# A one-layer vision transformer with windowed attention and gated expert attention

A Trainium2 kernel in raw Bass, and a series of changes to it. Each change is traced through the code, then its result is given.

`vit_tower` embeds 16 images of 36 tokens in two groups of eight, then runs six attention head pairs per group, two layer norms per group and a gated feed-forward branch built from attention-like experts. The float32 operands of the embedding and the projections are split into high and low float32r parts, so that `tensor` sums several matmuls per product. `tensor`, `scalar` and `vector` walk the same software pipeline over `LINE` and `STEPS`: `tensor` multiplies into PSUM, `scalar` copies and exponentiates, and `vector` does softmax, residuals and gating. Outside that pipeline `gpsimd` forms low weight parts and `sync` moves data. Projections rotate through three `proj` banks, and `plan` records for each use the semaphore count that frees its bank. All cross-engine order comes from explicit semaphore counts, and several large weight and input buffers are reused as views once their first contents are finished with.

## The inputs

The reference program's inputs, by name, type and shape:

~~~text
x: float32 [16, 3, 96, 96]
L0_tok_Wp: float32 [192, 768]
L0_tok_bp: float32 [192]
L0_attn_w_qkv: float32 [192, 2304]
L0_attn_w_out: float32 [768, 192]
L0_attn_b_out: float32 [192]
L0_ffn_Wqk: float32 [192, 384]
L0_ffn_bqk: float32 [384]
L0_ffn_Wv: float32 [3, 192, 64]
L0_ffn_bv: float32 [3, 64]
L0_ffn_conv_w: float32 [64, 1, 3]
L0_ffn_conv_b: float32 [64]
L0_ffn_glob: float32 [4, 64]
L0_ffn_pos_bias: float32 [64, 64]
L0_ffn_Wg1: float32 [192, 32]
L0_ffn_bg1: float32 [32]
L0_ffn_Wg2: float32 [32, 3]
L0_ffn_bg2: float32 [3]
L0_ffn_Wp: float32 [192, 192]
L0_ffn_bp: float32 [192]
~~~

## The kernel

This version passes the check below.

~~~python
from contextlib import ExitStack
import concourse.bass as bass
from concourse import mybir
F32 = mybir.dt.float32
F32R = mybir.dt.float32r
BF16 = mybir.dt.bfloat16
ALU = mybir.AluOpType
ACT = mybir.ActivationFunctionType
AX = mybir.AxisListType
IMAGES, TOK, SLOT = 16, 36, 64
GROUPS, GI = 2, 8
GT = GI * TOK
TILES = GI // 2
DIM, NCH = 192, 2
DUP = 256
PATCH, PK = 768, 6
PAIRS, HD = 6, 64
SCALE = 0.125
WINDOW_SIDE = 32
NEG = -1.0e30
C_IDENT, C_CAUSAL, C_OUTSIDE, C_EPS, C_MEAN = 0, 128, 164, 165, 166
C_END = C_MEAN + 128
B_TOK, B_OUT, B_FFN, B_QK, B_CONVW, B_CONVB, B_G1 = 0, 2, 4, 6, 10, 13, 14
B_END = 15
F_GATE = 512
F_VAL = F_GATE + 128
F_PROJ = F_VAL + DIM
F_END = F_PROJ + DUP
TOK_PIECES = [slice(0, 2), slice(2, 4), slice(4, 6)]
X_PIECES = [(0, ks) for ks in TOK_PIECES] + [(1, slice(0, 3)), (1, slice(3, 6))]
ATTN = [("attn", g, p) for g in range(GROUPS) for p in range(PAIRS)]
LINE = ATTN + [("ffn", 0, 0), ("ffn", 0, 1), None, None, None, ("ffn", 1, 0), ("ffn", 1, 1)]
QK_RING = 3
STEPS = {
    0: [("v", 0, 0), ("v", 0, 1)], 1: [("v", 0, 2), ("v", 0, 3)],
    4: [("v", 1, 0), ("v", 1, 1)], 5: [("v", 1, 2), ("v", 1, 3)],
    8: [("out", 0)], 9: [("mean", 0)], 10: [("var", 0)], 11: [("gate", 0), ("fv", 0)],
    14: [("out", 1)], 15: [("mean", 1)], 16: [("out2", 0), ("var", 1), ("mean2", 0)],
    17: [("gate", 1), ("fv", 1)], 18: [("var2", 0)], 21: [("out2", 1)], 22: [("mean2", 1)], 23: [("var2", 1)],
}
ITERATIONS = 24
SEQ = {}
for _i, _e in enumerate(LINE):
    if _e is not None:
        SEQ[_i] = len(SEQ)
ENTRY_OF = {LINE[_i]: _s for _i, _s in SEQ.items()}
entries = [LINE[_i] for _i in SEQ]
def vit_tower(nc, x_t, tok_w, w_qk, w_v, w_out, f_w, f_g2, f_bv, pos_bias, biases, consts, bf_consts, out_t):
    with ExitStack() as ctx:
        def sb(name, shape, dt=F32):
            return ctx.enter_context(nc.sbuf_tensor(name, shape, dt))
        def sem(name):
            return ctx.enter_context(nc.semaphore(name))
        x_f = sb("x_f", [128, GROUPS, PK, GT])
        x_hi = sb("x_hi", [128, GROUPS, PK, GT], F32R)
        x_lo = sb("x_lo", [128, GROUPS, PK, GT], F32R)
        tw_f = sb("tw_f", [128, PK, DUP])
        tw_hi = sb("tw_hi", [128, PK, DUP], F32R)
        tw_lo = sb("tw_lo", [128, PK, DUP], F32R)
        wqk_f = sb("wqk_f", [128, PAIRS, NCH, 256])
        wqk_hi = sb("wqk_hi", [128, PAIRS, NCH, 256], F32R)
        wqk_lo = sb("wqk_lo", [128, PAIRS, 256], F32R)
        wv_f = sb("wv_f", [128, NCH, PATCH])
        wv_hi = sb("wv_hi", [128, NCH, PATCH], F32R)
        wv_lo = sb("wv_lo", [128, PATCH], F32R)
        wo_f = sb("wo_f", [128, PAIRS, DUP])
        wo_hi = sb("wo_hi", [128, PAIRS, DUP], F32R)
        wo_lo = sb("wo_lo", [128, PAIRS, DUP], F32R)
        ffn_f = sb("ffn_f", [128, NCH, F_END])
        ffn_hi = sb("ffn_hi", [128, NCH, F_END], F32R)
        ffn_lo = sb("ffn_lo", [128, F_END], F32R)
        fg2_w = sb("fg2_w", [33, 3])
        bv_all = sb("bv_all", [128, DIM])
        bias = sb("bias", [128, B_END])
        const = sb("const", [128, C_END])
        bfc = sb("bfc", [128, 128 + 2 * TOK], BF16)
        posb = sb("posb", [128, TOK])
        posmask = sb("posmask", [128, TOK])
        ident = const[:, C_IDENT:C_IDENT + 128]
        outside = const[:, C_OUTSIDE:C_OUTSIDE + 1]
        eps = const[:, C_EPS:C_EPS + 1]
        mean_w = const[:, C_MEAN:C_MEAN + 128]
        ident_bf = bfc[:, 0:128]
        band_bf = bfc[:, 128:128 + TOK]
        causal_bf = bfc[:, 128 + TOK:128 + 2 * TOK]
        h_f = sb("h_f", [128, NCH, GROUPS, GT])
        h_hi = sb("h_hi", [128, NCH, IMAGES, SLOT], F32R)
        h_lo = sb("h_lo", [128, NCH, IMAGES, SLOT], F32R)
        n_seq = len(SEQ)
        q_t = sb("q_t", [128, QK_RING, GT])
        k_t = sb("k_t", [128, QK_RING, GT])
        qc_t = sb("qc_t", [HD, 2, GT])
        v_t = [sb("v_t", [128, TILES, PATCH])[:],
               x_f[:].rearrange("p g k t -> p (g k t)")[:, 0:TILES * PATCH].rearrange("p (j d) -> p j d", d=PATCH)]
        fv_t = wv_f[:].rearrange("p c (j d) -> p (c j) d", d=DIM)
        d_t = sb("d_t", [128, 2, GI, TOK])
        e_t = sb("e_t", [128, 2, GI, TOK])
        p_t = sb("p_t", [128, 2, GI, SLOT])
        pt_t = sb("pt_t", [128, 2, TILES, 2, 2, TOK])
        mx_t = sb("mx_t", [128, n_seq, 2, GI])
        z_t = sb("z_t", [128, n_seq, GI])
        sm_t = sb("sm_t", [128, n_seq, 3, GI])
        o_hi = x_hi
        o_lo = x_lo
        y_hi, y_lo = (t[:].rearrange("p k d -> p (k d)")[:, 0:GROUPS * 2 * GT].rearrange(
            "p (g c t) -> p g c t", g=GROUPS, c=2) for t in (tw_hi, tw_lo))
        r_t, c_t, sq_t, ln_t = (
            wqk_f[:].rearrange("p a c d -> p (a c d)")[:, n * NCH * GT:(n + 1) * NCH * GT].rearrange(
                "p (c t) -> p c t", c=NCH) for n in range(4))
        g1_t = sb("g1_t", [33, GI, 2, SLOT])
        n_ln, n_gm = 4 * NCH * GT, GROUPS * 8 * GI * 3
        gate_room = wqk_f[:].rearrange("p a c d -> p (a c d)")[:, n_ln:n_ln + n_gm + GROUPS * 8 * GI]
        gm = gate_room[:, 0:n_gm].rearrange("p (g z i e) -> p g z i e", g=GROUPS, z=8, e=3)
        gs = gate_room[:, n_gm:].rearrange("p (g z i) -> p g z i", g=GROUPS, z=8)
        wgt = sb("wgt", [128, GROUPS, 2, GI])
        out_s = tw_f[:].rearrange("p k d -> p (k d)")[:, 0:GROUPS * NCH * GT].rearrange(
            "p (g c t) -> p g c t", g=GROUPS, c=NCH)
        proj = [ctx.enter_context(nc.psum_tensor(f"proj{i}", [128, 512], F32)) for i in range(3)]
        score = [ctx.enter_context(nc.psum_tensor(f"score{i}", [128, 512], F32)) for i in range(2)]
        trans = ctx.enter_context(nc.psum_tensor("trans", [128, TILES, 2, SLOT], F32))
        outp = [ctx.enter_context(nc.psum_tensor(f"outp{i}", [128, 512], F32)) for i in range(2)]
        embed_bank = [[proj[0], proj[1]], [score[0], score[1]]]
        ld_const, ld_wv, ld_wo, ld_ffn, ld_small = (sem(s) for s in ("ld_const", "ld_wv", "ld_wo", "ld_ffn", "ld_small"))
        ld_x = [sem(f"ld_x{n}") for n in range(len(X_PIECES))]
        ld_tok = [sem(f"ld_tok{n}") for n in range(len(TOK_PIECES))]
        ld_qk = [sem(f"ld_qk{p}") for p in range(PAIRS // 2)]
        ld_bias = sem("ld_bias")
        st_out = sem("st_out")
        zeroed = sem("zeroed")
        tok_hi, tok_lo, x_hi_s, x_lo_s = (sem(s) for s in ("tok_hi", "tok_lo", "x_hi_s", "x_lo_s"))
        qk_hi, qk_lo, wv_hi_s, wv_lo_s, wo_hi_s, wo_lo_s = (
            sem(s) for s in ("qk_hi", "qk_lo", "wv_hi_s", "wv_lo_s", "wo_hi_s", "wo_lo_s"))
        posmask_s = sem("posmask_s")
        ffn_hi_s, ffn_lo_s, h1_hi_s, h1_lo_s = (sem(s) for s in ("ffn_hi_s", "ffn_lo_s", "h1_hi_s", "h1_lo_s"))
        embedded = sem("embedded")
        h_hi_s, h_f_s, h_lo_s = (sem(s) for s in ("h_hi_s", "h_f_s", "h_lo_s"))
        projected = sem("projected")
        scored = sem("scored")
        transposed = sem("transposed")
        attended = sem("attended")
        q_s, k_s = sem("q_s"), sem("k_s")
        v_s = sem("v_s")
        shifted, exped, zeroed_key, normed, pt_a, pt_d = (
            sem(s) for s in ("shifted", "exped", "outside_exped", "normed", "pt_a", "pt_d"))
        o_hi_s, o_lo_s = sem("o_hi_s"), sem("o_lo_s")
        res_s, cen_s, sq_s, rstd_s, h1_s = (sem(s) for s in ("res_s", "cen_s", "sq_s", "rstd_s", "h1_s"))
        g1_s, gate_exp, gate_exp2, gated, conv_s, fv_s = (
            sem(s) for s in ("g1_s", "gate_exp", "gate_exp2", "gated", "conv_s", "fv_s"))
        gate_d, gate_g, logit_s = sem("gate_d"), sem("gate_g"), sem("logit_s")
        outs = sem("outs")
        dve_chain, act_chain = sem("dve_chain"), sem("act_chain")
        uses, freed_by = {}, []
        def plan(kind, key, freed):
            uses[(kind, key)] = len(freed_by)
            freed_by.append(freed)
        n_res = n_stat = n_v = 0
        for i in range(ITERATIONS):
            if i in SEQ:
                plan("q", SEQ[i], (q_s, SEQ[i] + 1))
                plan("k", SEQ[i], (k_s, SEQ[i] + 1))
            for step in STEPS.get(i, ()):
                kind, g = step[0], step[1]
                if kind == "v":
                    n_v += 1
                    plan("v", (g, step[2], 0), (v_s, 2 * n_v - 1))
                    plan("v", (g, step[2], 1), (v_s, 2 * n_v))
                elif kind in ("out", "out2"):
                    for m in range(NCH):
                        n_res += 1
                        plan(kind, (g, m), (res_s, n_res))
                elif kind in ("mean", "mean2"):
                    plan(kind, g, (cen_s, len([u for u in uses if u[0] in ("mean", "mean2")]) + 1))
                elif kind in ("var", "var2"):
                    n_stat += 1
                    plan(kind, g, (act_chain, None))
                elif kind == "gate":
                    plan("g1", g, (g1_s, 2 * g + 2))
                elif kind == "fv":
                    plan("fv", (g, 0), (fv_s, 2 * g + 1))
                    plan("fv", (g, 1), (fv_s, 2 * g + 2))
                    plan("lg", g, (logit_s, g + 1))
        ln_order = [(s[0], s[1]) for i in range(ITERATIONS) for s in STEPS.get(i, ()) if s[0] in ("var", "var2")]
        ln_index = {s: n for n, s in enumerate(ln_order)}
        for (kind, key), n in list(uses.items()):
            if kind in ("var", "var2"):
                freed_by[n] = (rstd_s, ln_index[(kind, key)] + 1)
        norm_of = {("out", 0): ("var", 0), ("out", 1): ("var", 1), ("out2", 0): ("var2", 0), ("out2", 1): ("var2", 1)}
        def bank(kind, key):
            return proj[uses[(kind, key)] % 3]
        def hcols(t, g, c, rows=128):
            return t[0:rows, c, GI * g:GI * g + GI, 0:TOK]
        def by_image(ap):
            return ap.rearrange("p (i t) -> p i t", t=TOK)
        ZEROED = 6
        block = ctx.enter_context(nc.Block())
        @block.sync
        def _(sp):
            for n, ks in enumerate(TOK_PIECES):
                sp.dma_start(tw_f[:, ks], tok_w[:, ks]).then_inc(ld_tok[n], 16)
                sp.dma_start(x_f[:, 0, ks], x_t[:, 0, ks]).then_inc(ld_x[n], 16)
            for n, (g, ks) in enumerate(X_PIECES):
                if g:
                    sp.dma_start(x_f[:, g, ks], x_t[:, g, ks]).then_inc(ld_x[n], 16)
            sp.dma_start(bias[:], biases).then_inc(ld_bias, 16)
            for n in range(PAIRS // 2):
                sp.dma_start(wqk_f[:, 2 * n:2 * n + 2], w_qk[:, 2 * n:2 * n + 2]).then_inc(ld_qk[n], 16)
                if n == 0:
                    sp.dma_start(wv_f[:], w_v).then_inc(ld_wv, 16)
                    sp.dma_start(bfc[:], bf_consts).then_inc(ld_const, 16)
                    sp.dma_start(const[:], consts).then_inc(ld_const, 16)
            sp.dma_start(wo_f[:], w_out).then_inc(ld_wo, 16)
            sp.dma_start(ffn_f[:], f_w).then_inc(ld_ffn, 16)
            sp.dma_start(fg2_w[:], f_g2).then_inc(ld_small, 16)
            sp.dma_start(bv_all[:], f_bv).then_inc(ld_small, 16)
            sp.dma_start(posb[:], pos_bias).then_inc(ld_small, 16)
            for n, g in enumerate((0, 1)):
                sp.wait_ge(outs, n + 1)
                cols = slice(g * GT, (g + 1) * GT)
                sp.dma_start(out_t[0:128, cols], out_s[:, g, 0]).then_inc(st_out, 16)
                sp.dma_start(out_t[128:DIM, cols], out_s[0:64, g, 1]).then_inc(st_out, 16)
            sp.wait_ge(st_out, 32 * GROUPS)
        @block.gpsimd
        def _(pool):
            for t in (h_hi, h_lo, p_t, pt_t, g1_t):
                pool.memset(t[:].bitcast(F32), 0.0).then_inc(zeroed, 1)
            pool.wait_ge(zeroed, 5)
            pool.memset(g1_t[32:33], 1.0).then_inc(zeroed, 1)
            pool.wait_ge(zeroed, 6)
            def lo_part(lo, hi, raw, done, before):
                nc.gpsimd.tensor_tensor(lo, raw[:, 0], hi[:, 0].bitcast(F32), ALU.subtract).then_inc(done, 1)
                pool.wait_ge(done, before + 1)
                nc.gpsimd.tensor_tensor(hi[64:128, 1], raw[64:128, 1], hi[64:128, 1].bitcast(F32),
                                        ALU.subtract).then_inc(done, 1)
                pool.wait_ge(done, before + 2)
            for p in range(PAIRS):
                pool.wait_ge(qk_hi, p // 2 + 1)
                lo_part(wqk_lo[:, p], wqk_hi[:, p], wqk_f[:, p], qk_lo, 2 * p)
            pool.wait_ge(wo_hi_s, 1)
            nc.gpsimd.tensor_tensor(wo_lo[:], wo_f[:], wo_hi[:].bitcast(F32), ALU.subtract).then_inc(wo_lo_s, 1)
            pool.wait_ge(wo_lo_s, 1)
            pool.wait_ge(ffn_hi_s, 1)
            lo_part(ffn_lo[:], ffn_hi[:], ffn_f[:], ffn_lo_s, 0)
        @block.scalar
        def _(act):
            act.preload_act_table_set("natural_log_exp_and_others")
            for n, (g, ks) in enumerate(X_PIECES):
                if g == 0:
                    act.wait_ge(ld_tok[n], 16)
                    nc.scalar.activation(tw_hi[:, ks], tw_f[:, ks], ACT.Copy).then_inc(tok_hi, 1)
                act.wait_ge(ld_x[n], 16)
                nc.scalar.activation(x_hi[:, g, ks], x_f[:, g, ks], ACT.Copy).then_inc(x_hi_s, 1)
            def raw_hi(n):
                act.wait_ge(ld_qk[n], 16)
                nc.scalar.activation(wqk_hi[:, 2 * n:2 * n + 2], wqk_f[:, 2 * n:2 * n + 2],
                                     ACT.Copy).then_inc(qk_hi, 1)
            raw_hi(0)
            act.wait_ge(ld_wv, 16)
            nc.scalar.activation(wv_hi[:], wv_f[:], ACT.Copy).then_inc(wv_hi_s, 1)
            act.wait_ge(ld_bias, 16)
            act.wait_ge(zeroed, ZEROED)
            for n, (g, m) in enumerate((g, m) for g in range(GROUPS) for m in range(NCH)):
                act.wait_ge(embedded, n + 1)
                nc.scalar.activation(hcols(h_hi, g, m), by_image(embed_bank[g][m][:, 0:GT]), ACT.Identity,
                                     bias=bias[:, B_TOK + m:B_TOK + m + 1]).then_inc(h_hi_s, 1)
            def copy_q_k(n):
                kind, g, p = entries[n]
                if n >= QK_RING:
                    act.wait_ge(scored, n - QK_RING + 1)
                for which, (dst, name, done) in enumerate(((q_t, "q", q_s), (k_t, "k", k_s))):
                    act.wait_ge(projected, uses[(name, n)] + 1)
                    b = bank(name, n)[:, 0:GT]
                    if kind == "attn":
                        nc.scalar.activation(dst[:, n % QK_RING], b, ACT.Copy).then_inc(done, 1)
                    else:
                        col = B_QK + 2 * p + which
                        nc.scalar.activation(dst[:, n % QK_RING], b, ACT.Identity, bias=bias[:, col:col + 1]).then_inc(done, 1)
            def exp_scores(n):
                if n >= 2:
                    act.wait_ge(normed, n - 1)
                act.wait_ge(shifted, n + 1)
                nc.scalar.activation(e_t[:, n % 2], d_t[:, n % 2], ACT.Exp, scale=SCALE).then_inc(exped, 1)
                if entries[n][0] == "attn":
                    nc.scalar.activation(z_t[:, n], mx_t[:, n, 1], ACT.Exp, scale=-SCALE).then_inc(zeroed_key, 1)
            def copy_transposed(n):
                act.wait_ge(transposed, n + 1)
                if n >= 2:
                    act.wait_ge(attended, n - 1)
                nc.scalar.activation(pt_t[0:64, n % 2, :, :, 0], trans[0:64, :, :, 0:TOK], ACT.Copy).then_inc(pt_a, 1)
            def copy_outputs(n):
                kind, g, p = entries[n]
                act.wait_ge(attended, n + 1)
                dst = o_hi[:, g, p] if kind == "attn" else y_hi[:, g, p]
                nc.scalar.activation(dst, outp[n % 2][:, 0:GT], ACT.Copy).then_inc(o_hi_s, 1)
            def step(s):
                kind, g = s[0], s[1]
                if kind == "v":
                    for half in range(2):
                        u = (g, s[2], half)
                        act.wait_ge(projected, uses[("v", u)] + 1)
                        nc.scalar.activation(v_t[g][:, s[2], 384 * half:384 * half + 384], bank("v", u)[:, 0:384],
                                             ACT.Copy).then_inc(v_s, 1)
                elif kind in ("mean", "mean2"):
                    n = ln_index[(kind.replace("mean", "var"), g)]
                    act.wait_ge(cen_s, n + 1)
                    nc.scalar.activation(sq_t, c_t, ACT.Square).then_inc(sq_s, 1)
                elif kind in ("var", "var2"):
                    n = ln_index[(kind, g)]
                    act.wait_ge(projected, uses[(kind, g)] + 1)
                    nc.scalar.activation(ln_t[:, 0], bank(kind, g)[:, 0:GT], ACT.Ln, bias=eps).then_inc(act_chain, 1)
                    act.wait_ge(act_chain, n + 1)
                    nc.scalar.activation(ln_t[:, 1], ln_t[:, 0], ACT.Exp, scale=-0.5).then_inc(rstd_s, 1)
                    if kind == "var":
                        act.wait_ge(h1_s, g + 1)
                        nc.scalar.activation(h_hi[:, :, GI * g:GI * g + GI, 0:TOK].rearrange("p c i t -> p c i t"),
                                             h_f[:, :, g].rearrange("p c (i t) -> p c i t", t=TOK),
                                             ACT.Copy).then_inc(h1_hi_s, 1)
                elif kind == "gate":
                    act.wait_ge(projected, uses[("g1", g)] + 1)
                    src = by_image(bank("g1", g)[0:32, 0:GT])
                    if g:
                        act.wait_ge(logit_s, g)
                    for dup in range(2):
                        nc.scalar.activation(g1_t[0:32, :, dup, 0:TOK], src, ACT.Relu,
                                             bias=bias[0:32, B_G1:B_G1 + 1]).then_inc(g1_s, 1)
                elif kind == "fv":
                    act.wait_ge(gate_d, g + 1)
                    nc.scalar.activation(gm[:, g, 1], gm[:, g, 0], ACT.Exp).then_inc(gate_exp, 1)
                    act.wait_ge(gate_g, g + 1)
                    nc.scalar.activation(gm[:, g, 4], gm[:, g, 3], ACT.Exp).then_inc(gate_exp2, 1)
            for i in range(ITERATIONS):
                if i in SEQ:
                    copy_q_k(SEQ[i])
                if i - 3 in SEQ:
                    copy_outputs(SEQ[i - 3])
                if i - 2 in SEQ:
                    copy_transposed(SEQ[i - 2])
                if i - 1 in SEQ:
                    exp_scores(SEQ[i - 1])
                if i < 2:
                    raw_hi(i + 1)
                if i == 2:
                    act.wait_ge(ld_wo, 16)
                    nc.scalar.activation(wo_hi[:], wo_f[:], ACT.Copy).then_inc(wo_hi_s, 1)
                if i == 3:
                    act.wait_ge(ld_ffn, 16)
                    nc.scalar.activation(ffn_hi[:], ffn_f[:], ACT.Copy).then_inc(ffn_hi_s, 1)
                for s in STEPS.get(i, ()):
                    step(s)
        @block.vector
        def _(dve):
            chain = [0]
            def link(ins):
                chain[0] += 1
                ins.then_inc(dve_chain, 1)
                dve.wait_ge(dve_chain, chain[0])
            for n, (g, ks) in enumerate(X_PIECES):
                if g == 0:
                    dve.wait_ge(tok_hi, n + 1)
                    nc.vector.tensor_tensor(tw_lo[:, ks], tw_f[:, ks], tw_hi[:, ks].bitcast(F32),
                                            ALU.subtract).then_inc(tok_lo, 1)
                dve.wait_ge(x_hi_s, n + 1)
                nc.vector.tensor_tensor(x_lo[:, g, ks], x_f[:, g, ks], x_hi[:, g, ks].bitcast(F32),
                                        ALU.subtract).then_inc(x_lo_s, 1)
            dve.wait_ge(wv_hi_s, 1)
            nc.vector.tensor_tensor(wv_lo[:], wv_f[:, 0], wv_hi[:, 0].bitcast(F32), ALU.subtract).then_inc(wv_lo_s, 1)
            nc.vector.tensor_tensor(wv_hi[64:128, 1], wv_f[64:128, 1], wv_hi[64:128, 1].bitcast(F32),
                                    ALU.subtract).then_inc(wv_lo_s, 1)
            dve.wait_ge(ld_bias, 16)
            dve.wait_ge(zeroed, ZEROED)
            for n, (g, m) in enumerate((g, m) for g in range(GROUPS) for m in range(NCH)):
                dve.wait_ge(h_hi_s, n + 1)
                nc.vector.tensor_scalar(h_f[:, m, g], embed_bank[g][m][:, 0:GT],
                                        bias[:, B_TOK + m:B_TOK + m + 1], None, ALU.add).then_inc(h_f_s, 1)
                dve.wait_ge(h_f_s, n + 1)
                nc.vector.tensor_tensor(hcols(h_lo, g, m), by_image(h_f[:, m, g]), hcols(h_hi, g, m).bitcast(F32),
                                        ALU.subtract).then_inc(h_lo_s, 1)
            dve.wait_ge(ld_small, 16 * 3)
            dve.wait_ge(ld_const, 32)
            nc.vector.scalar_tensor_tensor(out=posmask[:], in0=posb[:], scalar=1.0 / SCALE,
                                           in1=const[:, C_CAUSAL:C_CAUSAL + TOK], op0=ALU.mult,
                                           op1=ALU.add).then_inc(posmask_s, 1)
            def shift_scores(n):
                kind, g, p = entries[n]
                s = by_image(score[n % 2][:, 0:GT])
                dve.wait_ge(scored, n + 1)
                if kind == "attn":
                    link(nc.vector.tensor_reduce(mx_t[:, n, 0], s, AX.X, ALU.max))
                    link(nc.vector.tensor_scalar(mx_t[:, n, 1], mx_t[:, n, 0], 0.0, None, ALU.max))
                else:
                    link(nc.vector.tensor_reduce(mx_t[:, n, 1], s, AX.X, ALU.max))
                if n >= 2:
                    dve.wait_ge(exped, n - 1)
                nc.vector.tensor_tensor(d_t[:, n % 2], s, mx_t[:, n, 1].unsqueeze(2).broadcast_to([128, GI, TOK]),
                                        ALU.subtract).then_inc(shifted, 1)
            def normalise(n):
                kind, g, p = entries[n]
                dve.wait_ge(exped, n + 1)
                link(nc.vector.tensor_reduce(sm_t[:, n, 0], e_t[:, n % 2], AX.X, ALU.add))
                if kind == "attn":
                    dve.wait_ge(zeroed_key, n + 1 if n < 12 else 12)
                    link(nc.vector.scalar_tensor_tensor(out=sm_t[:, n, 1], in0=z_t[:, n], scalar=outside,
                                                        in1=sm_t[:, n, 0], op0=ALU.mult, op1=ALU.add))
                    link(nc.vector.reciprocal(sm_t[:, n, 2], sm_t[:, n, 1]))
                else:
                    link(nc.vector.reciprocal(sm_t[:, n, 1], sm_t[:, n, 0]))
                    dve.wait_ge(gated, 3 * g + 3)
                    link(nc.vector.tensor_tensor(sm_t[:, n, 2], sm_t[:, n, 1], wgt[:, g, p], ALU.mult))
                if n >= 2:
                    dve.wait_ge(transposed, n - 1)
                nc.vector.tensor_tensor(p_t[:, n % 2, :, 0:TOK], e_t[:, n % 2],
                                        sm_t[:, n, 2].unsqueeze(2).broadcast_to([128, GI, TOK]),
                                        ALU.mult).then_inc(normed, 1)
            def copy_transposed(n):
                dve.wait_ge(transposed, n + 1)
                if n >= 2:
                    dve.wait_ge(attended, n - 1)
                nc.vector.tensor_copy(pt_t[64:128, n % 2, :, :, 1], trans[64:128, :, :, 0:TOK]).then_inc(pt_d, 1)
            def outputs_lo(n):
                kind, g, p = entries[n]
                dve.wait_ge(o_hi_s, n + 1)
                hi, lo = (o_hi[:, g, p], o_lo[:, g, p]) if kind == "attn" else (y_hi[:, g, p], y_lo[:, g, p])
                nc.vector.tensor_tensor(lo, outp[n % 2][:, 0:GT], hi.bitcast(F32), ALU.subtract).then_inc(o_lo_s, 1)
            def convolve(n):
                g = entries[n][1]
                dve.wait_ge(q_s, n + 1)
                if g:
                    dve.wait_ge(scored, n)
                q = by_image(q_t[0:HD, n % QK_RING])
                a, b = (by_image(qc_t[:, z]) for z in range(2))
                w = [bias[0:HD, B_CONVW + j:B_CONVW + j + 1] for j in range(3)]
                link(nc.vector.tensor_scalar(a, q, w[1], bias[0:HD, B_CONVB:B_CONVB + 1], ALU.mult, ALU.add))
                nc.vector.tensor_copy(b[:, :, 0:1], a[:, :, 0:1])
                link(nc.vector.scalar_tensor_tensor(out=b[:, :, 1:TOK], in0=q[:, :, 0:TOK - 1], scalar=w[0],
                                                    in1=a[:, :, 1:TOK], op0=ALU.mult, op1=ALU.add))
                link(nc.vector.tensor_copy(a[:, :, TOK - 1:TOK], b[:, :, TOK - 1:TOK]))
                nc.vector.scalar_tensor_tensor(out=a[:, :, 0:TOK - 1], in0=q[:, :, 1:TOK], scalar=w[2],
                                               in1=b[:, :, 0:TOK - 1], op0=ALU.mult, op1=ALU.add).then_inc(conv_s, 1)
            def gate(g):
                t = [gm[:, g, z] for z in range(8)]
                s = [gs[:, g, z] for z in range(8)]
                wide = lambda z: z.unsqueeze(2).broadcast_to([128, GI, 3])
                dve.wait_ge(projected, uses[("lg", g)] + 1)
                lg = bank("lg", g)[:, 0:3 * GI].rearrange("p (i e) -> p i e", e=3)
                link(nc.vector.tensor_reduce(s[0], lg, AX.X, ALU.max))
                link(nc.vector.tensor_tensor(t[0], lg, wide(s[0]), ALU.subtract))
                dve.sem_inc(gate_d, 1)
                dve.sem_inc(logit_s, 1)
                dve.wait_ge(gate_exp, g + 1)
                link(nc.vector.tensor_reduce(s[1], t[1], AX.X, ALU.add))
                link(nc.vector.reciprocal(s[2], s[1]))
                link(nc.vector.tensor_tensor(t[2], t[1], wide(s[2]), ALU.mult))
                link(nc.vector.tensor_reduce(s[3], t[2], AX.X, ALU.max))
                nc.vector.tensor_tensor(t[3], t[2], wide(s[3]), ALU.subtract).then_inc(gate_g, 1)
                g0, g1, g2 = (t[2][:, :, z] for z in range(3))
                nc.vector.tensor_tensor(s[4], g0, g1, ALU.min)
                link(nc.vector.tensor_tensor(s[5], g1, g2, ALU.min))
                keep = t[5]
                nc.vector.tensor_tensor(keep[:, :, 2], g2, s[4], ALU.is_gt)
                link(nc.vector.tensor_tensor(keep[:, :, 0], g0, s[5], ALU.is_ge))
                link(nc.vector.tensor_tensor(s[6], keep[:, :, 0], keep[:, :, 2], ALU.add))
                link(nc.vector.tensor_scalar(keep[:, :, 1], s[6], -1.0, 2.0, ALU.mult, ALU.add))
                dve.wait_ge(gate_exp2, g + 1)
                link(nc.vector.tensor_tensor(t[6], t[4], keep, ALU.mult))
                link(nc.vector.tensor_reduce(s[7], t[6], AX.X, ALU.add))
                link(nc.vector.reciprocal(s[0], s[7]))
                link(nc.vector.tensor_tensor(t[7], t[6], wide(s[0]), ALU.mult))
                nc.vector.tensor_copy(wgt[0:64, g, 0], t[7][0:64, :, 0]).then_inc(gated, 1)
                nc.vector.tensor_copy(wgt[64:128, g, 0], t[7][64:128, :, 1]).then_inc(gated, 1)
                nc.vector.tensor_copy(wgt[:, g, 1], t[7][:, :, 2]).then_inc(gated, 1)
            def step(s):
                kind, g = s[0], s[1]
                if kind in ("out", "out2"):
                    n = ln_index[norm_of[(kind, g)]]
                    if n:
                        dve.wait_ge(cen_s, n)
                    for m in range(NCH):
                        dve.wait_ge(projected, uses[(kind, (g, m))] + 1)
                        col = (B_OUT if kind == "out" else B_FFN) + m
                        nc.vector.scalar_tensor_tensor(out=r_t[:, m], in0=bank(kind, (g, m))[:, 0:GT],
                                                       scalar=bias[:, col:col + 1], in1=h_f[:, m, g], op0=ALU.add,
                                                       op1=ALU.add).then_inc(res_s, 1)
                elif kind in ("mean", "mean2"):
                    n = ln_index[(kind.replace("mean", "var"), g)]
                    dve.wait_ge(projected, uses[(kind, g)] + 1)
                    if n:
                        dve.wait_ge(sq_s, n)
                    nc.vector.tensor_tensor(c_t, r_t[:], bank(kind, g)[:, 0:GT].unsqueeze(1)
                                            .broadcast_to([128, NCH, GT]), ALU.subtract).then_inc(cen_s, 1)
                elif kind in ("var", "var2"):
                    n = ln_index[(kind, g)]
                    dve.wait_ge(rstd_s, n + 1)
                    dst = h_f[:, :, g] if kind == "var" else out_s[:, g]
                    nc.vector.tensor_tensor(dst, c_t, ln_t[:, 1].unsqueeze(1).broadcast_to([128, NCH, GT]),
                                            ALU.mult).then_inc(h1_s if kind == "var" else outs, 1)
                    if kind == "var":
                        dve.wait_ge(h1_hi_s, g + 1)
                        nc.vector.tensor_tensor(h_lo[:, :, GI * g:GI * g + GI, 0:TOK],
                                                h_f[:, :, g].rearrange("p c (i t) -> p c i t", t=TOK),
                                                h_hi[:, :, GI * g:GI * g + GI, 0:TOK].bitcast(F32),
                                                ALU.subtract).then_inc(h1_lo_s, 1)
                elif kind == "fv":
                    for z in range(2):
                        dve.wait_ge(projected, uses[("fv", (g, z))] + 1)
                        src = bank("fv", (g, z))[:, 0:2 * DIM].rearrange("p (j d) -> p j d", d=DIM)
                        nc.vector.tensor_tensor(fv_t[:, TILES * g + 2 * z:TILES * g + 2 * z + 2], src,
                                                bv_all[:].unsqueeze(1).broadcast_to([128, 2, DIM]),
                                                ALU.add).then_inc(fv_s, 1)
                    gate(g)
            for i in range(ITERATIONS):
                if i in SEQ and LINE[i][0] == "ffn" and LINE[i][2] == 0:
                    convolve(SEQ[i])
                if i - 3 in SEQ:
                    outputs_lo(SEQ[i - 3])
                if i - 1 in SEQ:
                    shift_scores(SEQ[i - 1])
                if i - 2 in SEQ:
                    copy_transposed(SEQ[i - 2])
                if i - 1 in SEQ:
                    normalise(SEQ[i - 1])
                for s in STEPS.get(i, ()):
                    step(s)
        @block.tensor
        def _(pe):
            def features(out, w_hi, w_lo, h, tokens_first=False):
                ops = [(w_hi[:, 0], h(h_hi, 0, 128)), (w_hi[:, 0], h(h_lo, 0, 128)), (w_lo, h(h_hi, 0, 128)),
                       (w_hi[:, 1], h(h_hi, 1, 128)), (w_hi[0:64, 1], h(h_lo, 1, 64))]
                for n, (a, b) in enumerate(ops):
                    if tokens_first:
                        a, b = b, a
                    ins = nc.tensor.matmul(out, a, b, start=(n == 0), stop=(n == len(ops) - 1))
                return ins
            def take(kind, key):
                n = uses[(kind, key)]
                if n >= 3:
                    pe.wait_ge(*freed_by[n - 3])
                return proj[n % 3]
            for n, (g, ks) in enumerate(X_PIECES):
                pe.wait_ge(x_lo_s, n + 1)
                if g == 0:
                    pe.wait_ge(tok_lo, n + 1)
                for k in range(ks.start, ks.stop):
                    for m in range(NCH):
                        cols = slice(128 * m, 128 * m + 128)
                        for z, (a, b) in enumerate(((tw_hi, x_hi), (tw_hi, x_lo), (tw_lo, x_hi))):
                            ins = nc.tensor.matmul(embed_bank[g][m][:, 0:GT], a[:, k, cols], b[:, g, k],
                                                   start=(k == 0 and z == 0), stop=(k == PK - 1 and z == 2))
                        if k == PK - 1:
                            ins.then_inc(embedded, 1)
            pe.wait_ge(zeroed, ZEROED)
            def project_qk(n):
                kind, g, p = entries[n]
                if kind == "attn":
                    pe.wait_ge(qk_lo, 2 * p + 2)
                    pe.wait_ge(h_lo_s, NCH * g + NCH)
                    pe.wait_ge(h_hi_s, NCH * g + NCH)
                    w_hi, w_lo = wqk_hi[:, p], wqk_lo[:, p]
                else:
                    pe.wait_ge(h1_lo_s, g + 1)
                    pe.wait_ge(ffn_lo_s, 2)
                    w_hi, w_lo = (w[..., 256 * p:256 * p + 256] for w in (ffn_hi, ffn_lo))
                for which, name in enumerate("qk"):
                    b = take(name, n)
                    cols = slice(128 * which, 128 * which + 128)
                    features(by_image(b[:, 0:GT]), w_hi[:, :, cols], w_lo[:, cols],
                             lambda t, c, rows: hcols(t, g, c, rows)).then_inc(projected, 1)
            def scores(n):
                kind, g, p = entries[n]
                out = by_image(score[n % 2][:, 0:GT])
                pe.wait_ge(k_s, n + 1)
                pe.wait_ge(q_s, n + 1)
                if n == 0:
                    pe.wait_ge(h_lo_s, NCH * GROUPS)
                    pe.wait_ge(ld_const, 32)
                if n >= 2:
                    pe.wait_ge(shifted, n - 1)
                if (kind, p) == ("ffn", 0):
                    pe.wait_ge(conv_s, g + 1)
                if (kind, p) == ("ffn", 1):
                    pe.wait_ge(posmask_s, 1)
                    idn, mask = ident, posmask[:]
                else:
                    idn, mask = ident_bf, band_bf if kind == "attn" else causal_bf
                nc.tensor.matmul(out, idn, mask.unsqueeze(1).broadcast_to([128, GI, TOK]), start=True, stop=False,
                                 skip_group_check=True)
                for im in range(GI):
                    cols = slice(TOK * im, TOK * im + TOK)
                    for h in range(2):
                        rows = slice(HD * h, HD * h + HD)
                        q = qc_t[:, 0, cols] if (kind, p, h) == ("ffn", 0, 0) else q_t[rows, n % QK_RING, cols]
                        ins = nc.tensor.matmul(score[n % 2][64 * h:64 * h + TOK, cols], q, k_t[rows, n % QK_RING, cols],
                                               start=False, stop=True, skip_group_check=True)
                ins.then_inc(scored, 1)
            def transposes(n):
                pe.wait_ge(normed, n + 1)
                if n >= 1:
                    pe.wait_ge(pt_a, n)
                    pe.wait_ge(pt_d, n)
                for j in range(TILES):
                    src = p_t[:, n % 2, 2 * j:2 * j + 2, :].rearrange("p i s -> p (i s)")
                    ins = nc.tensor.transpose(trans[:, j].rearrange("p h s -> p (h s)"), src, ident)
                ins.then_inc(transposed, 1)
            def outputs(n):
                kind, g, p = entries[n]
                pe.wait_ge(pt_a, n + 1)
                pe.wait_ge(pt_d, n + 1)
                if n >= 2:
                    pe.wait_ge(o_lo_s, n - 1)
                if kind == "attn":
                    pe.wait_ge(v_s, 2 * TILES * (g + 1))
                else:
                    pe.wait_ge(fv_s, 2 * g + 2)
                val = v_t[g] if kind == "attn" else fv_t[:, TILES * g:TILES * g + TILES]
                for j in range(TILES):
                    for h in range(2):
                        d = HD * (2 * p + h) if (kind, p) != ("ffn", 1) else 2 * HD
                        ins = nc.tensor.matmul(outp[n % 2][HD * h:HD * h + HD, 2 * TOK * j:2 * TOK * (j + 1)],
                                               val[:, j, d:d + HD], pt_t[:, n % 2, j, h].rearrange("p i t -> p (i t)"),
                                               start=True, stop=True)
                ins.then_inc(attended, 1)
            def step(s):
                kind, g = s[0], s[1]
                if kind == "v":
                    pe.wait_ge(wv_lo_s, 2)
                    for half in range(2):
                        b = take("v", (g, s[2], half))
                        im, cols = GI * g + 2 * s[2], slice(384 * half, 384 * half + 384)
                        features(b[:, 0:384], wv_hi[:, :, cols], wv_lo[:, cols],
                                 lambda t, c, rows: t[0:rows, c, im:im + 2, :].rearrange("p i s -> p (i s)"),
                                 tokens_first=True).then_inc(projected, 1)
                elif kind == "out":
                    pe.wait_ge(wo_lo_s, 1)
                    for m in range(NCH):
                        b = take("out", (g, m))
                        cols = slice(128 * m, 128 * m + 128)
                        for p in range(PAIRS):
                            pe.wait_ge(o_lo_s, ENTRY_OF[("attn", g, p)] + 1)
                            for z, (w, o) in enumerate(((wo_hi, o_hi), (wo_hi, o_lo), (wo_lo, o_hi))):
                                ins = nc.tensor.matmul(b[:, 0:GT], w[:, p, cols], o[:, g, p],
                                                       start=(p == 0 and z == 0), stop=(p == PAIRS - 1 and z == 2))
                        ins.then_inc(projected, 1)
                elif kind == "out2":
                    pe.wait_ge(o_lo_s, ENTRY_OF[("ffn", g, 1)] + 1)
                    for m in range(NCH):
                        b = take("out2", (g, m))
                        cols = slice(F_PROJ + 128 * m, F_PROJ + 128 * m + 128)
                        ops = [(ffn_hi[:, 0, cols], y_hi[:, g, 0]), (ffn_hi[:, 0, cols], y_lo[:, g, 0]),
                               (ffn_lo[:, cols], y_hi[:, g, 0]), (ffn_hi[:, 1, cols], y_hi[:, g, 1]),
                               (ffn_hi[0:64, 1, cols], y_lo[0:64, g, 1])]
                        for z, (w, y) in enumerate(ops):
                            ins = nc.tensor.matmul(b[:, 0:GT], w, y, start=(z == 0), stop=(z == 4))
                        ins.then_inc(projected, 1)
                elif kind in ("mean", "mean2", "var", "var2"):
                    n = ln_index[(kind.replace("mean", "var"), g)]
                    if kind.startswith("mean"):
                        pe.wait_ge(res_s, 2 * n + 2)
                        src = r_t
                    else:
                        pe.wait_ge(sq_s, n + 1)
                        src = sq_t
                    pe.wait_ge(ld_const, 32)
                    b = take(kind, g)
                    nc.tensor.matmul(b[:, 0:GT], mean_w, src[:, 0], start=True, stop=False)
                    nc.tensor.matmul(b[:, 0:GT], mean_w[0:64], src[0:64, 1], start=False, stop=True
                                     ).then_inc(projected, 1)
                elif kind == "gate":
                    pe.wait_ge(h1_lo_s, g + 1)
                    pe.wait_ge(ffn_lo_s, 2)
                    b = take("g1", g)
                    cols = slice(F_GATE, F_GATE + 128)
                    features(by_image(b[:, 0:GT]), ffn_hi[:, :, cols], ffn_lo[:, cols],
                             lambda t, c, rows: hcols(t, g, c, rows)).then_inc(projected, 1)
                elif kind == "fv":
                    cols = slice(F_VAL, F_VAL + DIM)
                    for z in range(2):
                        b = take("fv", (g, z))
                        for jj in range(2):
                            im = GI * g + 4 * z + 2 * jj
                            ins = features(b[:, DIM * jj:DIM * jj + DIM], ffn_hi[:, :, cols], ffn_lo[:, cols],
                                           lambda t, c, rows: t[0:rows, c, im:im + 2, :].rearrange("p i s -> p (i s)"),
                                           tokens_first=True)
                        ins.then_inc(projected, 1)
                    b = take("lg", g)
                    pe.wait_ge(ld_small, 16 * 3)
                    pe.wait_ge(g1_s, 2 * g + 2)
                    for im in range(GI):
                        ins = nc.tensor.matmul(b[:, 3 * im:3 * im + 3], g1_t[:, im].rearrange("p d s -> p (d s)"),
                                               fg2_w[:], start=True, stop=True)
                    ins.then_inc(projected, 1)
            for i in range(ITERATIONS):
                if i in SEQ:
                    project_qk(SEQ[i])
                if i - 3 in SEQ:
                    outputs(SEQ[i - 3])
                if i - 1 in SEQ:
                    scores(SEQ[i - 1])
                if i - 2 in SEQ:
                    transposes(SEQ[i - 2])
                for s in STEPS.get(i, ()):
                    step(s)
def kernel(**inputs):
    import ml_dtypes
    import numpy as np
    import concourse.bacc as bacc
    from concourse.bass_utils import run_bass_kernel_spmd
    f = {k: np.asarray(v) for k, v in inputs.items()}
    twice = lambda w: np.concatenate([w, w[..., 128:DIM]], axis=-1)
    chunks = lambda w: np.stack([w[0:128], np.concatenate([w[128:DIM]] * 2)], axis=1)
    x = f["x"].reshape(GROUPS, GI, 3, 6, 16, 6, 16).transpose(2, 4, 6, 0, 1, 3, 5)
    x = x.reshape(PK, 128, GROUPS, GT).transpose(1, 2, 0, 3)
    qkv = f["L0_attn_w_qkv"].reshape(DIM, PAIRS, 2, 3, HD)
    w_qk = chunks(qkv[:, :, :, 0:2].transpose(0, 1, 3, 2, 4).reshape(DIM, PAIRS, 256)).transpose(0, 2, 1, 3)
    wqk, bqk = f["L0_ffn_Wqk"].reshape(DIM, 2, 3, HD), f["L0_ffn_bqk"].reshape(2, 3, HD)
    order = [(0, 0), (0, 1), (1, 0), (1, 1), (0, 2), (0, 2), (1, 2), (1, 2)]
    f_w = np.concatenate([wqk[:, a, e] for a, e in order] + [f["L0_ffn_Wg1"], np.zeros((DIM, 96), np.float32)]
                         + list(f["L0_ffn_Wv"]) + [twice(f["L0_ffn_Wp"])], axis=1)
    biases = np.zeros((128, B_END), np.float32)
    for col, name in ((B_TOK, "L0_tok_bp"), (B_OUT, "L0_attn_b_out"), (B_FFN, "L0_ffn_bp")):
        biases[:, col:col + NCH] = twice(f[name]).reshape(NCH, 128).T
    for n in range(4):
        biases[:, B_QK + n] = np.concatenate([bqk[order[2 * n]], bqk[order[2 * n + 1]]])
    biases[0:HD, B_CONVW:B_CONVW + 3] = f["L0_ffn_conv_w"].reshape(HD, 3)
    biases[0:HD, B_CONVB] = f["L0_ffn_conv_b"]
    biases[0:32, B_G1] = f["L0_ffn_bg1"]
    pos_bias = np.zeros((128, TOK), np.float32)
    pos_bias[0:TOK] = pos_bias[64:64 + TOK] = f["L0_ffn_pos_bias"][0:TOK, 0:TOK]
    tok = np.arange(TOK)
    dist = tok[None, :] - tok[:, None]
    band, causal, outside = np.zeros((128, TOK)), np.zeros((128, TOK)), np.ones(128)
    for lo in (0, 64):
        band[lo:lo + TOK] = np.where(abs(dist) <= WINDOW_SIDE, 0.0, NEG)
        causal[lo:lo + TOK] = np.where(dist > 0, NEG, 0.0)
        outside[lo:lo + TOK] = 2 * WINDOW_SIDE + 1 - (abs(dist) <= WINDOW_SIDE).sum(1)
    consts = np.zeros((128, C_END), np.float32)
    consts[:, C_IDENT:C_IDENT + 128] = np.eye(128)
    consts[:, C_CAUSAL:C_CAUSAL + TOK] = causal
    consts[:, C_OUTSIDE] = outside
    consts[:, C_EPS] = 1e-5
    consts[:, C_MEAN:C_MEAN + 128] = 1.0 / DIM
    bf_consts = np.concatenate([np.eye(128), band, causal], axis=1).astype(ml_dtypes.bfloat16)
    arrays = {
        "x_t": x,
        "tok_w": twice(f["L0_tok_Wp"].T).reshape(PK, 128, DUP).transpose(1, 0, 2),
        "w_qk": w_qk,
        "w_v": chunks(qkv[:, :, :, 2].reshape(DIM, PATCH)),
        "w_out": twice(f["L0_attn_w_out"]).reshape(PAIRS, 128, DUP).transpose(1, 0, 2),
        "f_w": chunks(f_w),
        "f_g2": np.concatenate([f["L0_ffn_Wg2"], f["L0_ffn_bg2"][None]]),
        "f_bv": np.stack([f["L0_ffn_bv"].reshape(DIM)] * 128),
        "pos_bias": pos_bias, "biases": biases, "consts": consts, "bf_consts": bf_consts,
    }
    arrays = {k: np.ascontiguousarray(a) for k, a in arrays.items()}
    nc = bacc.Bacc("TRN2", target_bir_lowering=False, num_devices=1)
    args = [nc.dram_tensor(k, a.shape, mybir.dt.from_np(a.dtype), kind="ExternalInput").ap() for k, a in arrays.items()]
    out = nc.dram_tensor("out_t", (DIM, IMAGES * TOK), F32, kind="ExternalOutput").ap()
    vit_tower(nc, *args, out)
    got = run_bass_kernel_spmd(nc, [arrays], core_ids=[0]).results[0]["out_t"]
    return np.ascontiguousarray(got.T.reshape(IMAGES, TOK, DIM))
~~~

## The check

Each version is built for the chip and then run in the instruction-level simulator with its race detector on. The run must end, and the outputs must be finite and agree with the reference within bounds. A version can fail by a data race (a PSUM bank conflict among them), a semaphore race, a deadlock, NaN or inf, wrong values, a read of memory that it has not written, or a refusal by the build. The simulator fills memory that was never written with NaN and refuses most reads of bytes that still belong to an earlier tile.

## Change 1, to the kernel above

~~~diff
--- before.py
+++ after.py
@@ -35,10 +35,10 @@
     0: [("v", 0, 0), ("v", 0, 1)], 1: [("v", 0, 2), ("v", 0, 3)],
     4: [("v", 1, 0), ("v", 1, 1)], 5: [("v", 1, 2), ("v", 1, 3)],
     8: [("out", 0)], 9: [("mean", 0)], 10: [("var", 0)], 11: [("gate", 0), ("fv", 0)],
-    14: [("out", 1)], 15: [("mean", 1)], 16: [("out2", 0), ("var", 1), ("mean2", 0)],
-    17: [("gate", 1), ("fv", 1)], 18: [("var2", 0)], 21: [("out2", 1)], 22: [("mean2", 1)], 23: [("var2", 1)],
+    13: [("out", 1)], 14: [("mean", 1)], 15: [("var", 1)], 16: [("gate", 1), ("fv", 1), ("out2", 0)],
+    17: [("mean2", 0)], 18: [("var2", 0)], 20: [("out2", 1)], 21: [("mean2", 1)], 22: [("var2", 1)],
 }
-ITERATIONS = 24
+ITERATIONS = 23
 SEQ = {}
 for _i, _e in enumerate(LINE):
     if _e is not None:
@@ -328,14 +328,14 @@
                     act.wait_ge(gate_g, g + 1)
                     nc.scalar.activation(gm[:, g, 4], gm[:, g, 3], ACT.Exp).then_inc(gate_exp2, 1)
             for i in range(ITERATIONS):
-                if i in SEQ:
-                    copy_q_k(SEQ[i])
-                if i - 3 in SEQ:
-                    copy_outputs(SEQ[i - 3])
                 if i - 2 in SEQ:
                     copy_transposed(SEQ[i - 2])
                 if i - 1 in SEQ:
                     exp_scores(SEQ[i - 1])
+                if i in SEQ:
+                    copy_q_k(SEQ[i])
+                if i - 2 in SEQ:
+                    copy_outputs(SEQ[i - 2])
                 if i < 2:
                     raw_hi(i + 1)
                 if i == 2:
@@ -379,7 +379,7 @@
             nc.vector.scalar_tensor_tensor(out=posmask[:], in0=posb[:], scalar=1.0 / SCALE,
                                            in1=const[:, C_CAUSAL:C_CAUSAL + TOK], op0=ALU.mult,
                                            op1=ALU.add).then_inc(posmask_s, 1)
-            def shift_scores(n):
+            def softmax(n):
                 kind, g, p = entries[n]
                 s = by_image(score[n % 2][:, 0:GT])
                 dve.wait_ge(scored, n + 1)
@@ -392,8 +392,6 @@
                     dve.wait_ge(exped, n - 1)
                 nc.vector.tensor_tensor(d_t[:, n % 2], s, mx_t[:, n, 1].unsqueeze(2).broadcast_to([128, GI, TOK]),
                                         ALU.subtract).then_inc(shifted, 1)
-            def normalise(n):
-                kind, g, p = entries[n]
                 dve.wait_ge(exped, n + 1)
                 link(nc.vector.tensor_reduce(sm_t[:, n, 0], e_t[:, n % 2], AX.X, ALU.add))
                 if kind == "attn":
@@ -507,16 +505,14 @@
                                                 ALU.add).then_inc(fv_s, 1)
                     gate(g)
             for i in range(ITERATIONS):
-                if i in SEQ and LINE[i][0] == "ffn" and LINE[i][2] == 0:
-                    convolve(SEQ[i])
-                if i - 3 in SEQ:
-                    outputs_lo(SEQ[i - 3])
-                if i - 1 in SEQ:
-                    shift_scores(SEQ[i - 1])
                 if i - 2 in SEQ:
                     copy_transposed(SEQ[i - 2])
                 if i - 1 in SEQ:
-                    normalise(SEQ[i - 1])
+                    softmax(SEQ[i - 1])
+                if i in SEQ and LINE[i][0] == "ffn" and LINE[i][2] == 0:
+                    convolve(SEQ[i])
+                if i - 2 in SEQ:
+                    outputs_lo(SEQ[i - 2])
                 for s in STEPS.get(i, ()):
                     step(s)
         @block.tensor
@@ -629,11 +625,11 @@
                                  tokens_first=True).then_inc(projected, 1)
                 elif kind == "out":
                     pe.wait_ge(wo_lo_s, 1)
+                    pe.wait_ge(o_lo_s, ENTRY_OF[("attn", g, PAIRS - 1)] + 1)
                     for m in range(NCH):
                         b = take("out", (g, m))
                         cols = slice(128 * m, 128 * m + 128)
                         for p in range(PAIRS):
-                            pe.wait_ge(o_lo_s, ENTRY_OF[("attn", g, p)] + 1)
                             for z, (w, o) in enumerate(((wo_hi, o_hi), (wo_hi, o_lo), (wo_lo, o_hi))):
                                 ins = nc.tensor.matmul(b[:, 0:GT], w[:, p, cols], o[:, g, p],
                                                        start=(p == 0 and z == 0), stop=(p == PAIRS - 1 and z == 2))
@@ -687,14 +683,14 @@
                                                fg2_w[:], start=True, stop=True)
                     ins.then_inc(projected, 1)
             for i in range(ITERATIONS):
-                if i in SEQ:
-                    project_qk(SEQ[i])
-                if i - 3 in SEQ:
-                    outputs(SEQ[i - 3])
                 if i - 1 in SEQ:
                     scores(SEQ[i - 1])
                 if i - 2 in SEQ:
                     transposes(SEQ[i - 2])
+                if i in SEQ:
+                    project_qk(SEQ[i])
+                if i - 2 in SEQ:
+                    outputs(SEQ[i - 2])
                 for s in STEPS.get(i, ()):
                     step(s)
 def kernel(**inputs):
~~~

The change moves most of the later `STEPS` one iteration earlier, merges `shift_scores` and `normalise` into `softmax`, reorders the `scalar`, `vector` and `tensor` loops with outputs at `i - 2`, and hoists an `o_lo_s` wait. Two things are to be checked: whether the engines' new orders leave no cycle among `exped`, `q_s`, `attended` and the `proj` releases, and whether `r_t`, `c_t` and `sq_t` are rewritten only after their last readers.

In iteration i `tensor` runs `scores` for i - 1, `transposes` for i - 2, `project_qk` for i, then `outputs` for i - 2. `scores` needs nothing later than the iteration before. `softmax` raises `shifted` before waiting for `exped`, and stands before `convolve`; `exp_scores` stands before `copy_q_k`, so `q_s` never waits on a later `shifted`. `outputs` needs `pt_a` and `pt_d`, the first calls on `scalar` and `vector`, and `copy_outputs` then finds `attended`. In iteration 16 `lg` needs `g1_s` 4 from `scalar`'s earlier step, and the `out2` uses need `fv_s` 3 and 4, raised before `gate(1)`. The hoisted waits are for 6 and 12, covering all six pairs.

The norms run at 8–10, 13–15, 16–18 and 20–22. Rewriting `r_t` waits for `cen_s`, and that centering had waited for the mean matmul. Rewriting `c_t` waits for `sq_s`; the `var` multiplies are closed by `h1_hi_s`, and `softmax(15)`'s waited links follow `var2` of group 0 on a queue the Trainium skill's PSUM page calls strict FIFO. `scalar` waits for the variance matmul's `projected` before the next `Square` rewrites `sq_t`.

Verdict: it passes the check.

Result: the version passed the check.

## Change 2, on top of change 1

~~~diff
--- before.py
+++ after.py
@@ -108,10 +108,8 @@
             wqk_f[:].rearrange("p a c d -> p (a c d)")[:, n * NCH * GT:(n + 1) * NCH * GT].rearrange(
                 "p (c t) -> p c t", c=NCH) for n in range(4))
         g1_t = sb("g1_t", [33, GI, 2, SLOT])
-        n_ln, n_gm = 4 * NCH * GT, GROUPS * 8 * GI * 3
-        gate_room = wqk_f[:].rearrange("p a c d -> p (a c d)")[:, n_ln:n_ln + n_gm + GROUPS * 8 * GI]
-        gm = gate_room[:, 0:n_gm].rearrange("p (g z i e) -> p g z i e", g=GROUPS, z=8, e=3)
-        gs = gate_room[:, n_gm:].rearrange("p (g z i) -> p g z i", g=GROUPS, z=8)
+        gm = sb("gm", [128, GROUPS, 8, GI, 3])
+        gs = sb("gs", [128, GROUPS, 8, GI])
         wgt = sb("wgt", [128, GROUPS, 2, GI])
         out_s = tw_f[:].rearrange("p k d -> p (k d)")[:, 0:GROUPS * NCH * GT].rearrange(
             "p (g c t) -> p g c t", g=GROUPS, c=NCH)
~~~

The change gives `gm` and `gs` SBUF tensors of their own, where they were views into the `wqk_f` allocation. Two things are to be checked: whether all `sb` allocations, with these two added, still fit in the usable bytes of an SBUF partition, and whether `gate` and the `scalar` exponentials write every element of `gm` and `gs` before anything reads it.

Each `sb` call is entered on `ctx`, so all tensors are held together. Bytes per partition before `gm` are: `x_f`, `x_hi`, `x_lo` 41,472; the `tw` three 18,432; `wqk` 30,720; `wv` 15,360; `wo` 18,432; `ffn` 21,760; `fg2_w` to `posmask` 2,704; `h_f`, `h_hi`, `h_lo` 20,992; `q_t`, `k_t`, `qc_t` 9,216; `v_t` 12,288; `d_t` to `pt_t` 13,312; `mx_t`, `z_t`, `sm_t` 3,072; `g1_t` 4,096. The sum is 211,856.

The Trainium skill's SBUF page gives 224 KiB per partition less 16 KiB of descriptor scratch, which is about 208 KiB. That leaves about 1,000 bytes before any padding. `gm` is 2 · 8 · 8 · 3 floats, or 1,536 bytes, and does not fit; `gs` would ask for another 512.

In `gate`, `t[0]`, `t[2]`, `t[3]`, all three columns of `keep`, `t[6]` and `t[7]` are written before use, `scalar` writes planes 1 and 4, and each `s` plane is written before its reader. That place is in order, but allocation stops at the `gm` line.

Verdict: the build refuses it.

Result: the version was refused by the build.

~~~text
AssertionError: ran out of SBUF while allocating tensor gm (dt.float32[128, 2, 8, 8, 3]); need 1536B, have 896B (base=228448, top=229344)
  line 749, in kernel: vit_tower(nc, *args, out)
  line 111, in vit_tower: gm = sb("gm", [128, GROUPS, 8, GI, 3])
  line 51, in sb: return ctx.enter_context(nc.sbuf_tensor(name, shape, dt))
~~~

## Change 3, on top of change 1

~~~diff
--- before.py
+++ after.py
@@ -35,10 +35,10 @@
     0: [("v", 0, 0), ("v", 0, 1)], 1: [("v", 0, 2), ("v", 0, 3)],
     4: [("v", 1, 0), ("v", 1, 1)], 5: [("v", 1, 2), ("v", 1, 3)],
     8: [("out", 0)], 9: [("mean", 0)], 10: [("var", 0)], 11: [("gate", 0), ("fv", 0)],
-    13: [("out", 1)], 14: [("mean", 1)], 15: [("var", 1)], 16: [("gate", 1), ("fv", 1), ("out2", 0)],
-    17: [("mean2", 0)], 18: [("var2", 0)], 20: [("out2", 1)], 21: [("mean2", 1)], 22: [("var2", 1)],
+    14: [("out", 1)], 15: [("mean", 1)], 16: [("out2", 0), ("var", 1), ("mean2", 0)],
+    17: [("gate", 1), ("fv", 1)], 18: [("var2", 0)], 21: [("out2", 1)], 22: [("mean2", 1)], 23: [("var2", 1)],
 }
-ITERATIONS = 23
+ITERATIONS = 24
 SEQ = {}
 for _i, _e in enumerate(LINE):
     if _e is not None:
~~~

The change returns `STEPS` from entry 13 onward to the earlier timetable and `ITERATIONS` to 24, keeping the reordered engine loops and `softmax`. Two things are to be checked: whether `out2`, `var` and `mean2` in iteration 16 use `r_t`, `c_t` and `sq_t` only after earlier users finish, and whether `gate` and `fv` in iteration 17 can get `proj` banks and raise `gated` before `softmax` needs it.

In iteration 16 the three engines take `out2` of group 0, `var` of group 1 and `mean2` of group 0 in that order; their norm indices are 2, 1 and 2. `out2` rewrites `r_t` after `cen_s` 2, and that centering had waited for its mean matmul. The `var` multiply reads `c_t` and raises `h1_s` to 2; `vector` then waits for `h1_hi_s` 2, and `mean2` also waits for `sq_s` 2, before `c_t` changes. `scalar` waits for the `var` matmul's `projected` before its later `Square` rewrites `sq_t`. `tensor` holds the `mean2` matmul for `res_s` 6, two from each of three residual steps.

In iteration 17 the uses are `q`, `k`, `g1`, two `fv` and `lg`, which wait for `res_s` 6, `rstd_s` 2, `cen_s` 3, `q_s` 15, `k_s` 15 and `g1_s` 4. The first three come from iteration 16. `copy_q_k(14)` gives the next two ahead of `scalar`'s `gate` step, which gives the last before any wait for `gate_d`. `convolve(14)` needs only `q_s` 15 and an older `scored` 14. `gate(1)` brings `gated` to 6, and `softmax(14)` asks for 6 in iteration 18.

Verdict: it passes the check.

Result: the version passed the check.
